# Layer 1 channel attention: computing the query and key norms by a free-axis reduction against transposed weights, with the Gram product copied out on ScalarE

A Trainium2 kernel in raw Bass, reviewed for correctness before it was run.

## The reference

~~~python
import numpy as np
import jax
import jax.numpy as jnp
def _softmax(x, axis=-1):
    return jax.nn.softmax(x, axis=axis)
def _gelu(x):
    return jax.nn.gelu(x, approximate=True)
def _silu(x):
    return jax.nn.silu(x)
def _sigmoid(x):
    return jax.nn.sigmoid(x)
def _layernorm(x, axis=-1, eps=1e-05):
    m = jnp.mean(x, axis=axis, keepdims=True)
    v = jnp.var(x, axis=axis, keepdims=True)
    return (x - m) / jnp.sqrt(v + eps)
def _scatter_add(tgt, idx, src, axis=0):
    return tgt.at[idx].add(src)
def _segment_sum(src, seg, n):
    return jax.ops.segment_sum(src, seg, n)
kernel_name = 'mk_recurrent_d2_jaxref_r8_7746d0'
def setup_inputs(seed: int=0):
    np.random.seed(seed)
    _w = jnp.asarray
    def _L0_attn_setup():
        import jax, jax.numpy as jnp
        import numpy as np
        import math
        D_MODEL = 128
        N_HEADS = 16
        D_K = D_MODEL // N_HEADS
        MAX_REL = 128
        def _rel_bias_matrix(rel_bias, seq_len):
            pos = jnp.arange(seq_len)
            rel = pos[:, None] - pos[None, :]
            idx = jnp.clip(rel, -MAX_REL, MAX_REL) + MAX_REL
            return rel_bias[:, idx]
        key = jax.random.key(seed)
        ks = jax.random.split(key, 10)
        B, S = (2, 256)
        std = 1.0 / math.sqrt(D_MODEL)
        inp = {'x': jax.random.normal(ks[0], (B, S, D_MODEL), dtype=jnp.float32), 'Wq': jax.random.normal(ks[1], (D_MODEL, D_MODEL), dtype=jnp.float32) * std, 'bq': jnp.zeros((D_MODEL,), dtype=jnp.float32), 'Wk': jax.random.normal(ks[2], (D_MODEL, D_MODEL), dtype=jnp.float32) * std, 'bk': jnp.zeros((D_MODEL,), dtype=jnp.float32), 'Wv': jax.random.normal(ks[3], (D_MODEL, D_MODEL), dtype=jnp.float32) * std, 'bv': jnp.zeros((D_MODEL,), dtype=jnp.float32), 'Wo': jax.random.normal(ks[4], (D_MODEL, D_MODEL), dtype=jnp.float32) * std, 'bo': jnp.zeros((D_MODEL,), dtype=jnp.float32), 'rel_bias': jax.random.normal(ks[5], (N_HEADS, 2 * MAX_REL + 1), dtype=jnp.float32) * 0.02}
        return inp
    _L0_attn_in = _L0_attn_setup()
    def _L0_ffn_setup():
        import jax, jax.numpy as jnp
        import numpy as np
        B, S, D, E, H, DO = (4, 256, 128, 8, 512, 128)
        TOP_K = 2
        LN_EPS = 1e-05
        key = jax.random.key(seed)
        ks = jax.random.split(key, 9)
        s = 0.02
        return {'x': jax.random.normal(ks[0], (B, S, D), dtype=jnp.float32), 'W1': jax.random.normal(ks[1], (E, D, H), dtype=jnp.float32) * s, 'b1': jnp.zeros((E, H), dtype=jnp.float32), 'W2': jax.random.normal(ks[2], (E, H, DO), dtype=jnp.float32) * s, 'b2': jnp.zeros((E, DO), dtype=jnp.float32), 'gate_W': jax.random.normal(ks[3], (D, E), dtype=jnp.float32) * s, 'shared_W': jax.random.normal(ks[4], (D, DO), dtype=jnp.float32) * s, 'shared_b': jnp.zeros((DO,), dtype=jnp.float32), 'gamma': jnp.ones((DO,), dtype=jnp.float32), 'beta': jnp.zeros((DO,), dtype=jnp.float32)}
    _L0_ffn_in = _L0_ffn_setup()
    def _L1_attn_setup():
        import jax, jax.numpy as jnp
        import numpy as np
        DIM = 128
        DIM_HEADS = 128
        HEADS = 8
        DHEAD = DIM_HEADS // HEADS
        EPS = 1e-06
        def _l2norm(t, axis=-1):
            n = jnp.sqrt(jnp.sum(t * t, axis=axis, keepdims=True))
            return t / jnp.maximum(n, 1e-12)
        key = jax.random.key(seed)
        k1, k2, k3 = jax.random.split(key, 3)
        x = jax.random.normal(k1, (8, 512, DIM), dtype=jnp.float32)
        norm_weight = jnp.ones((DIM,), dtype=jnp.float32)
        w_qkv = jax.random.normal(k2, (3 * DIM_HEADS, DIM), dtype=jnp.float32) * (1.0 / np.sqrt(DIM))
        temperature = jnp.zeros((HEADS, 1, 1), dtype=jnp.float32)
        w_out = jax.random.normal(k3, (DIM, DIM_HEADS), dtype=jnp.float32) * (1.0 / np.sqrt(DIM_HEADS))
        return {'x': x, 'norm_weight': norm_weight, 'w_qkv': w_qkv, 'temperature': temperature, 'w_out': w_out}
    _L1_attn_in = _L1_attn_setup()
    def _L1_ffn_setup():
        import jax, jax.numpy as jnp
        import numpy as np
        key = jax.random.key(seed)
        ks = jax.random.split(key, 6)
        B, L, D, E = (4, 256, 128, 4)
        H = 4 * D
        x = jax.random.normal(ks[0], (B, L, D), dtype=jnp.float32)
        rW1 = jax.random.normal(ks[1], (D, 2 * D), dtype=jnp.float32) * (2.0 / D) ** 0.5
        rb1 = jnp.zeros((2 * D,), dtype=jnp.float32)
        rW2 = jax.random.normal(ks[2], (2 * D, E), dtype=jnp.float32) * (2.0 / (2 * D)) ** 0.5
        rb2 = jnp.zeros((E,), dtype=jnp.float32)
        We1 = jax.random.normal(ks[3], (E, D, H), dtype=jnp.float32) * (2.0 / D) ** 0.5
        be1 = jnp.zeros((E, H), dtype=jnp.float32)
        We2 = jax.random.normal(ks[4], (E, H, D), dtype=jnp.float32) * (2.0 / H) ** 0.5
        be2 = jnp.zeros((E, D), dtype=jnp.float32)
        return {'x': x, 'rW1': rW1, 'rb1': rb1, 'rW2': rW2, 'rb2': rb2, 'We1': We1, 'be1': be1, 'We2': We2, 'be2': be2}
    _L1_ffn_in = _L1_ffn_setup()
    _d = {'L0_attn_x': _L0_attn_in['x'], 'L0_attn_Wq': _L0_attn_in['Wq'], 'L0_attn_bq': _L0_attn_in['bq'], 'L0_attn_Wk': _L0_attn_in['Wk'], 'L0_attn_bk': _L0_attn_in['bk'], 'L0_attn_Wv': _L0_attn_in['Wv'], 'L0_attn_bv': _L0_attn_in['bv'], 'L0_attn_Wo': _L0_attn_in['Wo'], 'L0_attn_bo': _L0_attn_in['bo'], 'L0_attn_rel_bias': _L0_attn_in['rel_bias'], 'L0_ffn_W1': _L0_ffn_in['W1'], 'L0_ffn_b1': _L0_ffn_in['b1'], 'L0_ffn_W2': _L0_ffn_in['W2'], 'L0_ffn_b2': _L0_ffn_in['b2'], 'L0_ffn_gate_W': _L0_ffn_in['gate_W'], 'L0_ffn_shared_W': _L0_ffn_in['shared_W'], 'L0_ffn_shared_b': _L0_ffn_in['shared_b'], 'L0_ffn_gamma': _L0_ffn_in['gamma'], 'L0_ffn_beta': _L0_ffn_in['beta'], 'L1_attn_norm_weight': _L1_attn_in['norm_weight'], 'L1_attn_w_qkv': _L1_attn_in['w_qkv'], 'L1_attn_temperature': _L1_attn_in['temperature'], 'L1_attn_w_out': _L1_attn_in['w_out'], 'L1_ffn_rW1': _L1_ffn_in['rW1'], 'L1_ffn_rb1': _L1_ffn_in['rb1'], 'L1_ffn_rW2': _L1_ffn_in['rW2'], 'L1_ffn_rb2': _L1_ffn_in['rb2'], 'L1_ffn_We1': _L1_ffn_in['We1'], 'L1_ffn_be1': _L1_ffn_in['be1'], 'L1_ffn_We2': _L1_ffn_in['We2'], 'L1_ffn_be2': _L1_ffn_in['be2']}
    _x0 = _d['L0_attn_x']
    _d['L0_attn_x'] = jax.random.normal(jax.random.fold_in(jax.random.key(seed), 1), (16, 256, 128), dtype=_x0.dtype)
    del _x0
    return _d
def reference(L0_attn_x, L0_attn_Wq, L0_attn_bq, L0_attn_Wk, L0_attn_bk, L0_attn_Wv, L0_attn_bv, L0_attn_Wo, L0_attn_bo, L0_attn_rel_bias, L0_ffn_W1, L0_ffn_b1, L0_ffn_W2, L0_ffn_b2, L0_ffn_gate_W, L0_ffn_shared_W, L0_ffn_shared_b, L0_ffn_gamma, L0_ffn_beta, L1_attn_norm_weight, L1_attn_w_qkv, L1_attn_temperature, L1_attn_w_out, L1_ffn_rW1, L1_ffn_rb1, L1_ffn_rW2, L1_ffn_rb2, L1_ffn_We1, L1_ffn_be1, L1_ffn_We2, L1_ffn_be2):
    def _L0_attn_ref(x, Wq, bq, Wk, bk, Wv, bv, Wo, bo, rel_bias):
        import jax, jax.numpy as jnp
        import numpy as np
        import math
        D_MODEL = 128
        N_HEADS = 16
        D_K = D_MODEL // N_HEADS
        MAX_REL = 128
        def _rel_bias_matrix(rel_bias, seq_len):
            pos = jnp.arange(seq_len)
            rel = pos[:, None] - pos[None, :]
            idx = jnp.clip(rel, -MAX_REL, MAX_REL) + MAX_REL
            return rel_bias[:, idx]
        B, S, _ = x.shape
        def proj(W, b):
            y = x @ W.T + b
            return y.reshape(B, S, N_HEADS, D_K).transpose(0, 2, 1, 3)
        Q, K, V = (proj(Wq, bq), proj(Wk, bk), proj(Wv, bv))
        scores = jnp.einsum('bhqd,bhkd->bhqk', Q, K) / math.sqrt(D_K)
        scores = scores + _rel_bias_matrix(rel_bias, S)[None]
        attn = jax.nn.softmax(scores, axis=-1)
        out = jnp.einsum('bhqk,bhkd->bhqd', attn, V)
        out = out.transpose(0, 2, 1, 3).reshape(B, S, D_MODEL)
        return out @ Wo.T + bo
    def _L0_ffn_ref(x, W1, b1, W2, b2, gate_W, shared_W, shared_b, gamma, beta):
        import jax, jax.numpy as jnp
        import numpy as np
        B, S, D, E, H, DO = (4, 256, 128, 8, 512, 128)
        TOP_K = 2
        LN_EPS = 1e-05
        d = x.shape[-1]
        flat = x.reshape(-1, d)
        n_exp = gate_W.shape[-1]
        probs = jax.nn.softmax(flat @ gate_W, axis=-1)
        topk_w, topk_idx = jax.lax.top_k(probs, TOP_K)
        topk_w = topk_w / topk_w.sum(axis=-1, keepdims=True)
        combine = (jax.nn.one_hot(topk_idx, n_exp, dtype=flat.dtype) * topk_w[..., None]).sum(axis=1)
        out = 0.5 * jax.nn.gelu(flat @ shared_W + shared_b, approximate=False)
        for e in range(n_exp):
            h = jax.nn.gelu(flat @ W1[e] + b1[e], approximate=False)
            out = out + combine[:, e:e + 1] * (h @ W2[e] + b2[e])
        mean = out.mean(axis=-1, keepdims=True)
        var = ((out - mean) ** 2).mean(axis=-1, keepdims=True)
        out = (out - mean) * jax.lax.rsqrt(var + LN_EPS) * gamma + beta
        return out.reshape(*x.shape[:-1], out.shape[-1])
    def _L1_attn_ref(x, norm_weight, w_qkv, temperature, w_out):
        import jax, jax.numpy as jnp
        import numpy as np
        DIM = 128
        DIM_HEADS = 128
        HEADS = 8
        DHEAD = DIM_HEADS // HEADS
        EPS = 1e-06
        def _l2norm(t, axis=-1):
            n = jnp.sqrt(jnp.sum(t * t, axis=axis, keepdims=True))
            return t / jnp.maximum(n, 1e-12)
        b, n, _ = x.shape
        ms = jnp.mean(x * x, axis=-1, keepdims=True)
        xn = x * jax.lax.rsqrt(ms + EPS) * norm_weight
        qkv = jnp.einsum('bnc,oc->bno', xn, w_qkv)
        qkv = qkv.reshape(b, n, 3, HEADS, DHEAD).transpose(2, 0, 3, 4, 1)
        q, k, v = (qkv[0], qkv[1], qkv[2])
        q = _l2norm(q)
        k = _l2norm(k)
        q = q * jnp.exp(temperature)
        sim = jnp.einsum('bhin,bhjn->bhij', q, k)
        attn = jax.nn.softmax(sim, axis=-1)
        out = jnp.einsum('bhij,bhjn->bhin', attn, v)
        out = out.transpose(0, 3, 1, 2).reshape(b, n, HEADS * DHEAD)
        return jnp.einsum('bnc,oc->bno', out, w_out)
    def _L1_ffn_ref(x, rW1, rb1, rW2, rb2, We1, be1, We2, be2):
        import jax, jax.numpy as jnp
        import numpy as np
        E = We1.shape[0]
        top_k = min(2, E)
        rh = jax.nn.gelu(x @ rW1 + rb1, approximate=False)
        router_logits = rh @ rW2 + rb2
        router_probs = jax.nn.softmax(router_logits, axis=-1)
        expert_weights, expert_indices = jax.lax.top_k(router_probs, top_k)
        one_hot = jax.nn.one_hot(expert_indices, E, dtype=x.dtype)
        token_mask = one_hot.sum(axis=2)
        combine_w = (one_hot * expert_weights[..., None]).sum(axis=2)
        out = jnp.zeros_like(x)
        for e in range(E):
            xi = x * token_mask[..., e:e + 1]
            h = jax.nn.gelu(xi @ We1[e] + be1[e], approximate=False)
            yo = h @ We2[e] + be2[e]
            out = out + yo * combine_w[..., e:e + 1]
        return out
    x = L0_attn_x
    xn = _layernorm(x, axis=-1)
    s = _L0_attn_ref(xn, L0_attn_Wq, L0_attn_bq, L0_attn_Wk, L0_attn_bk, L0_attn_Wv, L0_attn_bv, L0_attn_Wo, L0_attn_bo, L0_attn_rel_bias)
    g = _silu(_L0_ffn_ref(xn, L0_ffn_W1, L0_ffn_b1, L0_ffn_W2, L0_ffn_b2, L0_ffn_gate_W, L0_ffn_shared_W, L0_ffn_shared_b, L0_ffn_gamma, L0_ffn_beta))
    x = x + s * g
    xn = _layernorm(x, axis=-1)
    s = _L1_attn_ref(xn, L1_attn_norm_weight, L1_attn_w_qkv, L1_attn_temperature, L1_attn_w_out)
    g = _silu(_L1_ffn_ref(xn, L1_ffn_rW1, L1_ffn_rb1, L1_ffn_rW2, L1_ffn_rb2, L1_ffn_We1, L1_ffn_be1, L1_ffn_We2, L1_ffn_be2))
    x = x + s * g
    return x
_drawn_inputs = setup_inputs
def setup_inputs(seed=0):
    import zlib
    import numpy as np
    out = dict(_drawn_inputs(seed))
    spreads = {'L0_attn_bq': (0.0, 0.8),
     'L0_attn_bk': (0.0, 2.0),
     'L0_attn_bv': (0.0, 0.1),
     'L0_attn_bo': (0.0, 0.1),
     'L0_ffn_b1': (0.0, 0.344),
     'L0_ffn_b2': (0.0, 0.1),
     'L0_ffn_shared_b': (0.0, 0.1),
     'L0_ffn_gamma': (1.0, 0.2),
     'L0_ffn_beta': (0.0, 0.537),
     'L1_attn_norm_weight': (1.0, 0.2),
     'L1_attn_temperature': (0.0, 2.0),
     'L1_ffn_rb1': (0.0, 0.457),
     'L1_ffn_rb2': (0.0, 0.406),
     'L1_ffn_be1': (0.0, 0.754),
     'L1_ffn_be2': (0.0, 0.746)}
    factors = {'L0_attn_rel_bias': 28.051}
    for name, (base, spread) in spreads.items():
        noise = np.random.default_rng([zlib.crc32(name.encode()), seed]).standard_normal(out[name].shape)
        drawn = base * np.exp(spread * noise) if base else spread * noise
        out[name] = jnp.asarray(drawn.astype(out[name].dtype))
    for name, factor in factors.items():
        out[name] = (out[name] * factor).astype(out[name].dtype)
    return out
~~~

## The kernel before

This version passed the check below.

Parts that the change does not touch are left out, as marked.

~~~python
import concourse.bass as bass
from concourse import mybir
from contextlib import ExitStack
import itertools
NB, S, D = 16, 256, 128
P = 128
T = NB * S // P
H0, DK = 16, 8
MAXREL = 128
NREL = 2 * MAXREL + 1
E0, E1, HID = 8, 4, 512
HC = HID // P
H1, DH1 = 8, 16
TS = 256
TOPK = 2
NPAIR = H0 // 2
VSLOT = 16
VPITCH = VSLOT + 2 * (DK + 1)
VCOLS = VSLOT + DK + 1
NSC = 8
NWB = 4
XW = D + 2
TOK = NB * S
EROWS = 4
NOWHERE = 1e6
ND = 3
TA = T // 2
LEAD = 10
OUT_PARTS = ((0, 12), (12, 19), (19, 25), (25, 29), (29, T))
CHUNKS = (((0, 8), (8, 16), (16, 24), (24, T)), ((0, 12), (12, 19), (19, 25), (25, T)))
GATED = ((0,), (1,), (2,), (3, 4))
MID1 = 19
AHEAD = 3
LONE = 11
EARLY = 4
TURN = {0: 0, 1: 1, 2: 2, 3: 3, 5: 4, 6: 5, 7: 6, 8: 7}
TD = ND * S // P
NDJ = ND * E1
NDA = NDJ - 2
def tiles_for(experts, tokens):
    return (tokens * TOPK - experts) // TS + experts
SINGLES = E1 - 1
PAIRS = (TOK - TD * P) * TOPK // TS
NBLK = SINGLES + 2 * PAIRS
NJ0, NJ1 = -(-tiles_for(E0, TOK) // NWB) * NWB, SINGLES + PAIRS
LONELY = (9, 13, 17)
SPANS = ((0, 2), (2, 5), (5, 7))
FIRST = (0, TD)
DENSE = (0, NDJ)
NJA = tiles_for(E0, TA * P)
NJB = tiles_for(E1, (MID1 - TD) * P) + SINGLES
NFULL = LONELY[0]
# ... lines 53 to 63 left out
NPART = 3
LIMITS = E1 + NPART * E1
SHIFTED, NEVER = 100.0, 1000.0
LOOPED = (-(-NJA // NWB), NJ1 // NWB)
NSLOT = max(NJ0, NJ1) * TS
EMPTIES = [-(-n // (P * 4)) for n in (NJ0 * TS, (NBLK + 2) * P)]
WROW = HID + HC * D + HC + D
EXT = 2 * S - 1
RUNS = (3, 2, 1)
NPIECE = max(RUNS)
TERMS = sum(RUNS)
TROWS = TERMS * DK
STK = TROWS + 1
LOADS = 2 * len(RUNS)
NRING = 3
HALF = P // 2
BW = S + P
PACK = (2 * D, D, E0, D, D, 2 * D, D, D, 2 * D, 2, 2 * E1, 5)
WPACK = sum(PACK)
VGS = D + E0 + D
VECTORS = 3 * D + E1
LN_EPS, RMS_EPS = 1e-5, 1e-6
QSCALE = float(DK) ** -0.5
OFF = -1e30
class Steps:
# ... lines 89 to 101 left out
    def leave(self, turns):
        assert self.k == self.per, (self.k, self.per)
        self.base, self.k, self.it = self.base + turns * self.per, 0, None
def staged(stages, lo=0, hi=NB):
    for i in range(lo, hi + max(lag for _, lag in stages)):
        for stage, lag in stages:
# ... lines 108 to 113 left out
def some(ap, at, n):
    return ap[:, at:at + n] if isinstance(at, int) else ap[:, bass.ds(at, n)]
def one(ap, at):
    return ap[:, at, :] if isinstance(at, int) else ap[:, bass.ds(at, 1), :].rearrange("p o d -> p (o d)")
def over(ap, n):
# ... lines 119 to 122 left out
def build(nc, x, wpack, vectors, shb, relb, wcat0, wcat1, out):
    fp32, bf16, i32, u32 = mybir.dt.float32, mybir.dt.bfloat16, mybir.dt.int32, mybir.dt.uint32
    ALU, ACT, AX = mybir.AluOpType, mybir.ActivationFunctionType, mybir.AxisListType
    ext_dram = nc.dram_tensor("ext_dram", [H0, EXT], fp32, kind="Internal").ap()
    extb_dram = nc.dram_tensor("extb_dram", [H0, EXT], bf16, kind="Internal").ap()
    stk_dram = nc.dram_tensor("stk_dram", [NB, 2 * NPIECE, D, S], bf16, kind="Internal").ap()
    xg_dram = [nc.dram_tensor(f"xg_dram{l}", [EMPTIES[l] * P * EROWS, XW], fp32, kind="Internal").ap() for l in range(2)]
    yg_dram = [nc.dram_tensor(f"yg_dram{l}", [TOPK * TOK + (NJ0, NJ1)[l] * TS, D], fp32, kind="Internal").ap() for l in range(2)]
    ctx = ExitStack()
    with ctx:
        def sb(name, shape, dt=fp32):
            return ctx.enter_context(nc.sbuf_tensor(name, shape, dt))
        def sem(name):
            return ctx.enter_context(nc.semaphore(name))
# ... lines 137 to 150 left out
        for n in PACK:
            parts.append(packed[:, at:at + n])
            at += n
        wqk_sb, wv_sb, gate_sb, shw_sb, wo_sb, wqk1_sb, wv1_sb, wo1_sb, rw1_sb, rb1_sb, rw2_sb, cols = parts
        rw2_sb = rw2_sb.rearrange("p (c e) -> p c e", c=2)
        vgs_sb = packed[:, 2 * D:2 * D + VGS]
# ... lines 157 to 164 left out
        empty = sb("empty", [P, EROWS * XW])
        ident = sb("ident", [P, P])
        identb = sb("identb", [P, P], bf16)
        turnb = sb("turnb", [P, P], bf16)
        below = sb("below", [P, P])
        ones = sb("ones", [P, P])
        blockm = sb("blockm", [P, P])
        eidx = sb("eidx", [P, E0])
# ... lines 173 to 226 left out
        qkf, qkr = ([s[:, 0:2 * S].rearrange("p (i s) -> p i s", i=2) for s in scores[0:2]],
                    scores[2][:, 0:2 * S].rearrange("p (i s) -> p i s", i=2))
        pieces = [yyf[:, TOK + u * 3 * S:TOK + (u + 1) * 3 * S].bitcast(bf16).rearrange("p (a s) -> p a s", s=S)
                  for u in range(NRING)]
        take = carve()
        wb = [take(WROW)]
        xg = [take(2 * XW).rearrange("p (s w) -> p s w", s=2) for _ in range(2)]
        take(H0 // 2 * S - WROW - 4 * XW)
        wb += [take(WROW) for _ in range(NWB - 1)]
        hb = [take(HC * TS).rearrange("p (c s) -> p c s", c=HC) for _ in range(2)]
        yb = [take(2 * D).rearrange("p (s d) -> p s d", s=2) for _ in range(2)]
        yid = [take(2).bitcast(i32) for _ in range(NWB)]
        yw = [take(2) for _ in range(NWB)]
        xTd = [biasA[:, :, :].rearrange("p h b -> p (h b)").bitcast(fp32)[:, b * S:(b + 1) * S] for b in range(NB // 2)]
        take = carve(biasT[:, :, :].rearrange("p h b -> p (h b)"), H0 * BW)
        cc = [take(D) for _ in range(2)]
        uu = take(NB * D).rearrange("p (b o) -> p b o", b=NB)
        pr = [take(2 * D) for _ in range(2)]
        x2 = [take(2 * D).rearrange("p (j d) -> p j d", j=2) for _ in range(2)]
        nsq = take(2 * NB).rearrange("p (b k) -> p b k", b=NB)
        rin = take(2 * NB).rearrange("p (b k) -> p b k", b=NB)
        nt1, nt2 = take(2 * NB), take(2 * NB)
        gk = [take(D) for _ in range(2)]
        gm = [take(D) for _ in range(2)]
        at1 = [take(D) for _ in range(2)]
        an = [take(D) for _ in range(2)]
        ms = [take(D) for _ in range(2)]
        ps_ = [take(D) for _ in range(2)]
        nm1 = [take(1) for _ in range(2)]
        sm1 = [take(1) for _ in range(2)]
        rs1 = [take(1) for _ in range(2)]
        wide = [ctx.enter_context(nc.psum_tensor(f"wide{i}", [P, 1024], fp32)) for i in range(4)]
        bank = [wide[i // 2][:, i % 2 * 512:(i % 2 + 1) * 512] for i in range(8)]
        bv_c, nw_c, temp_c = (cols[:, i:i + 1] for i in range(2, 5))
        bqs_c, et_c, bq_c, bk_c = (more[:, i:i + 1] for i in range(4))
        s_x = [sem(f"x{q}_loaded") for q in range(4)]
        s_w0, s_w, s_wf = sem("first_weights_loaded"), sem("weights_loaded"), sem("weights_folded")
# ... lines 264 to 280 left out
        def rows_T(b, u):
            return xTd[b] if b < NB // 2 else yy[:, 1, 2 * b:2 * b + 2, :].rearrange("p k d -> p (k d)")
        def phase_sems(phase, l, names):
            return {n: sem(f"{phase}{l}_{n}") for n in names}
        PRE = ["xs", "T", "xT", "gs", "lg"]
        KEPT_LOGITS = (2 + NB, 2 + 2)
        pre = [phase_sems("pre", 0, PRE + ["sh", "shb", "shg", "qkv", "qkf", "hi", "v", "split", "pieces", "stored0", "stored1", "stored2"]),
               phase_sems("pre", 1, PRE + ["rh1", "rhs"])]
        ROU = ["lgx", "exped", "A", "cum", "kept", "slots", "routed", "scattered", "tail"]
        rou = [phase_sems("route", l, ROU) for l in range(2)]
        MOE = ["W0", "W1", "W2", "W3", "xg0", "xg1", "T", "xT", "up", "gelu", "down", "yb", "y", "ids",
               "stored0", "stored1"]
        moe = [phase_sems("experts", l, MOE) for l in range(2)]
        COM = ["z", "silu", "x1"]
        s_chosen = [sem(f"choices{q}_fetched") for q in range(4)]
        com = [phase_sems("combine", 0, COM + ["stats", "normed"]), phase_sems("combine", 1, COM + ["dense"])]
        s_out = sem("out_stored")
        A0 = phase_sems("attend", 0, ["init", "stk00", "stk01", "stk10", "stk11", "v_sb", "A", "Ared", "mT", "nmT", "M0", "M1", "B", "Sv", "Sa", "Sp", "E", "PV", "oTs",
                                      "To", "on", "Tn", "onT", "wo", "s", "s2"])
        A1 = phase_sems("attend", 1, ["x2", "C", "Cs", "U", "pr", "nn", "nns", "G", "gk", "GT", "gm", "mx", "exp", "rs", "an", "M", "Ms", "Pm", "Ps", "F", "s"])
        NW0, NW = 3, 4
        NEMPTY = EMPTIES
        @block.sync
        def _(sp):
            sp.dma_start(ext_sb[:, S - 1 - MAXREL:S + MAXREL], relb).then_inc(s_relb, 16)
            xv = x.rearrange("(t p) d -> p t d", p=P)
            def load_x(c):
                sp.dma_start(x_sb[:, c * 8:c * 8 + 8, :], xv[:, c * 8:c * 8 + 8, :]).then_inc(s_x[c], 16)
            load_x(0)
            for dst, src in ((packed[:, 0:3 * D], wpack[:, 0:3 * D]),
                             (packed[:, 3 * D:2 * D + VGS], wpack[:, 4 * D:4 * D + E0 + D]),
                             (more[:, 2:4], wpack[:, WPACK - 5:WPACK - 3].rearrange("(h d) i -> d h i", d=DK))):
                sp.dma_start(dst, src).then_inc(s_w0, 16)
            load_x(1)
            load_x(2)
            for dst, src in ((packed[:, 2 * D + VGS:3 * D + VGS], wpack[:, 3 * D:4 * D]),
                             (packed[:, 3 * D + VGS:WPACK], wpack[:, 3 * D + VGS:WPACK]),
                             (vec[:, :], vectors.partition_broadcast(P)), (shb_bc[:, :], shb.partition_broadcast(P))):
# ... lines 319 to 492 left out
        def _(pool):
# ... lines 494 to 500 left out
            st.did(g.iota(sloti[0][:, 0:1], pattern=[[1, 1]], base=0, channel_multiplier=1))
            g.memset(ones[:, :], 1.0).then_inc(s_c, 1)
            st.did(g.memset(empty[:, :], 0.0))
            st.did(g.iota(toki[:, :], pattern=[[P, T]], base=0, channel_multiplier=1))
# ... lines 505 to 528 left out
            pool.wait_ge(s_c, 10)
            g.tensor_copy(identb[:, :], ident[:, :]).then_inc(s_c, 1)
            def normalise(b):
                for j in range(2):
# ... lines 533 to 560 left out
            def follow_second_attention(n):
                half = T - FIRST[1]
                if n < half and n >= LEAD and n % 2 == 0:
                    pool.wait_ge(A1["nns"], 2 + min(NB, n - LEAD + 2))
                elif n >= half + LEAD and n % 2 == 0:
                    pool.wait_ge(A1["s"], 1 + min(NB, (n - half - LEAD) * 3 // 4 + 1))
            def mark_choice(l, k, lo=0, hi=T):
                st.did(g.tensor_scalar(xn_sb[l][:, lo:hi, D], tokf[:, lo:hi], float(k * TOK), None, ALU.add))
# ... lines 569 to 635 left out
        def _(pe):
# ... lines 637 to 670 left out
            def route_pe(l, ne, prefix, total):
# ... lines 672 to 674 left out
                mm(prefix[:, 0:n], below[:, :], rt[3][:, lo:lo + n], start=True, stop=True)
                mm(total[:, 0:n], ones[:, :], rt[3][:, lo:lo + n], start=True, stop=True).then_inc(rou[l]["cum"], 1)
            a = A0
            PA, PB, PO, PX = wide[0:2], wide[2], bank[6], bank[7]
# ... lines 679 to 757 left out
            def project_out(b):
# ... lines 759 to 761 left out
                last.then_inc(a["wo"], 1)
            def attend(b, u, turn, back=2, ahead=True):
                for t in range(NPAIR):
                    if t == 5 and ahead:
# ... lines 766 to 803 left out
            XT, HP, YP = bank[0:2], (bank[2:4], bank[4:6]), bank[6:8]
# ... lines 805 to 812 left out
            def down_rows(m, j, v, n=2):
# ... lines 814 to 816 left out
                for s_ in range(n):
                    for c in range(HC):
                        last = mm(YP[u][:, s_ * D:(s_ + 1) * D], hb[u][:, c, s_ * P:(s_ + 1) * P],
                                  wb[v][:, HID + c * D:HID + (c + 1) * D], start=(c == 0), stop=(c == HC - 1))
                last.then_inc(m["down"], 1)
            def tile_steps(l):
                m = moe[l]
                def transposes(j, u, half, n=2):
                    pe.wait_ge(m[f"xg{u}"], half * 16 + 16)
                    pe.wait_ge(m["xT"], j + 1)
                    for s_ in range(n):
                        last = tr(XT[u][:, s_ * P:(s_ + 1) * P], xg[u][:, s_, 0:D], ident[:, :])
                    last.then_inc(m["T"], 1)
                def up(j, v, fourth, n=2):
# ... lines 831 to 835 left out
                return transposes, up, down
            attend(NB - 1, 1, 0, ahead=False)
            transposes, up, down = tile_steps(0)
            pe.wait_ge(a["Ared"], NB * NPAIR)
# ... lines 840 to 875 left out
            def transpose_normalised(b, u=0, turn=0):
                pe.wait_ge(pre[1]["xs"], b + 1)
                pe.wait_ge(pre[1]["xT"], b + 1 if b == 1 or b >= NB // 2 else b + 2)
                for j in range(2):
                    last = tr(turned_bank(b)[:, j * P:(j + 1) * P], one(xn_sb[1], b * 2 + j)[:, 0:D], ident[:, :])
                last.then_inc(pre[1]["T"], 1)
            def router_hidden(b, u, turn=0):
                pe.wait_ge(pre[1]["xT"], b + 3)
                pe.wait_ge(pre[1]["rhs"], b + 1 if b >= NB // 2 else b + 2)
                for c in range(2):
                    last = mm(hidden_bank(b)[:, c * S:(c + 1) * S], rw1_sb[:, c * P:(c + 1) * P], rows_T(b, u),
                              start=True, stop=True)
                last.then_inc(pre[1]["rh1"], 1)
            def router_logits(b, u, turn=0):
                pe.wait_ge(pre[1]["rhs"], b + 3)
                for j in range(2):
                    at = (b * 2 + j) % TA * E1
                    for c in range(2):
                        last = mm(logit_rows(b // (NB // 2))[:, at:at + E1], rh[u][:, c, j * P:(j + 1) * P],
                                  rw2_sb[:, c, :], start=(c == 0), stop=(c == 1))
                last.then_inc(pre[1]["gs"], 1)
# ... lines 897 to 911 left out
                        router_logits(b - 1, (b - 1) % 2)
                    router_hidden(b, b % 2)
                elif j == NDA - 1:
                    router_logits(NB // 2 - 1, 1)
                if j == 1:
                    pe.wait_ge(moe[0]["y"], NJ0 + 4)
                if j:
                    down_rows(m, j - 1, (j - 1) % NWB)
                if j in TURN and TURN[j] + 3 < NB // 2:
                    transpose_normalised(TURN[j] + 3)
            down_rows(m, NDA - 1, (NDA - 1) % NWB)
            pe.wait_ge(m["gelu"], NDA * 4 + 8)
            pe.wait_ge(pre[1]["lg"], 2 + 1)
            staged([(transpose_normalised, 1), (router_hidden, 2), (router_logits, 3)], NB // 2, NB)
            pe.wait_ge(pre[1]["lg"], 2 + 2)
            for j in (NDA, NDA + 1):
                up_rows(m, j, j % NWB, xTd[j // E1])
            down_rows(m, NDA, NDA % NWB)
            route_pe(1, E1, bank[0], bank[1])
            down_rows(m, NDA + 1, (NDA + 1) % NWB)
            pe.wait_ge(rou[1]["kept"], 1)
            a = A1
            def gram(b, u, turn):
                pe.wait_ge(a["x2"], b + 1)
                pe.wait_ge(a["Cs"], b + 1)
                for j in range(2):
                    last = mm(bank[u][:, 0:D], x2[u][:, j, :], x2[u][:, j, :], start=(j == 0), stop=(j == 1))
                last.then_inc(a["C"], 1)
            def gram_times_weights(b, u, turn):
                pe.wait_ge(a["Cs"], b + 3)
                pe.wait_ge(a["pr"], b + 1)
                mm(bank[2 + u][:, 0:2 * D], cc[u], wqk1_sb[:, :], start=True, stop=True).then_inc(a["U"], 1)
            def norms(b, u, turn):
                pe.wait_ge(a["pr"], b + 3)
                pe.wait_ge(a["nns"], b + 1)
                for k in range(2):
                    last = mm(bank[4 + u][:, k:k + 1], pr[u][:, k * D:(k + 1) * D], ones[:, 0:1], start=True, stop=True)
                last.then_inc(a["nn"], 1)
            staged([(gram, 1), (gram_times_weights, 2), (norms, 3)])
            pe.wait_ge(a["nns"], NB + 2)
            def similarity(b, u, turn):
                pe.wait_ge(a["gk"], b + 1)
                mm(bank[2 + u][:, 0:D], wqk1_sb[:, D:2 * D], one(uu, b), start=True, stop=True).then_inc(a["G"], 1)
            def transpose_similarity(b, u, turn):
                pe.wait_ge(a["gk"], b + 3)
                pe.wait_ge(a["gm"], b + 1)
                tr(bank[4 + u][:, 0:P], gk[u], ident[:, :]).then_inc(a["GT"], 1)
            def weights_times_out(b, u, turn):
                pe.wait_ge(a["an"], b + 3)
                pe.wait_ge(a["Ms"], b + 1)
                mm(bank[6][:, 0:D], an[u], wo1_sb[:, :], start=True, stop=True).then_inc(a["M"], 1)
            def times_values(b, u, turn):
                pe.wait_ge(a["Ms"], b + 2)
                pe.wait_ge(a["Ps"], b + 1)
                mm(bank[1][:, 0:D], wv1_sb[:, :], ms[u], start=True, stop=True).then_inc(a["Pm"], 1)
            def rows_times_all(b, u, turn):
                pe.wait_ge(a["Ps"], b + 2)
                if b:
                    pe.wait_ge(a["s"], b)
                for j in range(2):
                    last = mm(bank[7 * u][:, j * D:(j + 1) * D], rows_T(b, u)[:, j * P:(j + 1) * P], ps_[u], start=True, stop=True)
                last.then_inc(a["F"], 1)
            pe.wait_ge(m["y"], NDJ + 4)
            staged([(similarity, 0), (transpose_similarity, 1), (weights_times_out, 3), (times_values, 4),
                    (rows_times_all, 5)])
            pe.wait_ge(a["s"], NB + 1)
            experts(1, NJ1)
        @block.scalar
        def _(act):
            A = nc.scalar.activation
# ... lines 982 to 985 left out
            for m in moe:
                act.sem_inc(m["gelu"], 8)
            for n, c in (("Cs", 2), ("Ms", 1), ("Ps", 1)):
                act.sem_inc(A1[n], c)
            act.wait_ge(s_c, 11)
            for u in range(2):
                A(kst[u].rearrange("p t s -> p (t s)"), ones[:, 0:1].broadcast_to([P, H0 // 2 * S]), ACT.Copy).then_inc(s_fill, 1)
            act.wait_ge(s_w0, 16 * NW0)
            A(wqk_dh[:, :].rearrange("p (i d h) -> p i d h", i=2, d=DK),
              wqk_sb.rearrange("p (i h d) -> p i d h", i=2, d=DK), ACT.Copy).then_inc(s_act, 1)
            act.wait_ge(s_wf, 1)
            def pre_act():
                m = pre[0]
                def transposed(b, u, turn):
                    act.wait_ge(m["T"], b + 1)
                    act.wait_ge(m["gs"], b + 1)
                    A(xT[u][:, :], bank[u][:, 0:2 * P], ACT.Copy).then_inc(m["xT"], 1)
                def projected(b, u, turn):
                    act.wait_ge(m["qkv"], b + 1)
# ... lines 1005 to 1010 left out
                    if b == 2:
                        act.wait_ge(s_extd, 32)
                    A(pieces[b % NRING][:, 0:6:5, :], qkf[u], ACT.Copy).then_inc(m["hi"], 1)
                def keep_shared(b, u, turn):
                    act.wait_ge(m["v"], b + 3)
                    A(some(sh_sb, b * 2, 2), gated(b)[:, :].rearrange("p (j c) -> p j c", j=2)[:, :, D + E0:VGS], ACT.Copy
                      ).then_inc(m["sh"], 1)
                def shared(b, u, turn):
                    if b < LONE - 1:
                        keep_shared(b, u, turn)
                def shared_at_once(b, u, turn):
                    if b >= LONE - 1:
                        keep_shared(b, u, turn)
                staged([(transposed, 1), (shared, 3), (projected, 2), (shared_at_once, 2)])
            def scale_temperature():
                act.wait_ge(s_w, 16 * NW)
# ... lines 1027 to 1033 left out
            def transposed_again(b, u, turn=0):
                act.wait_ge(pre[1]["T"], b + 1)
                A(rows_T(b, u), turned_bank(b)[:, 0:2 * P], ACT.Copy).then_inc(pre[1]["xT"], 1)
            def hidden(b, u, turn=0):
                act.wait_ge(pre[1]["rh1"], b + 3)
# ... lines 1039 to 1048 left out
            PO, PX = bank[6], bank[7]
            def fetch_values(n, u):
# ... lines 1051 to 1054 left out
                A(bass.AP(tensor=va.tensor, offset=va.offset, ap=[list(va.ap)[0], [VPITCH, 2 * NPAIR], [VCOLS, 2], [1, DK]]),
                  src.rearrange("p k (m v d) -> p (k m) v d", v=2, d=DK), ACT.Copy).then_inc(a["v_sb"], 1)
            def copy_maxima(n, g):
                act.wait_ge(a["mT"], n * 2 + (g + 1))
                if not isinstance(n, int) or n:
                    act.wait_ge(a[f"M{g}"], n * 32)
                A(nmaxT[g][0:H0 // 2, :], PX.bitcast(bf16)[0:H0 // 2, 0:S], ACT.Copy).then_inc(a["nmT"], 1)
            def copy_half(b, half, first=False):
                act.wait_ge(a["PV"], b * 4 + (2 * half + 2))
                if not first:
                    act.wait_ge(a["To"], b + 1)
                A(oT[:, half, :], PO[:, 0:S], ACT.Copy).then_inc(a["oTs"], 1)
            def add_value_bias(b):
                act.wait_ge(a["Tn"], b + 1)
                A(onT, PX[:, 0:2 * P], ACT.Identity, bias=bv_c).then_inc(a["onT"], 1)
            def take_scores(b, t):
                act.wait_ge(a["B"], b * NPAIR + (t + 1))
                if not isinstance(b, int) or b:
                    act.wait_ge(a["PV"], b * 4 + (t // 2 - 3))
                A(scores[t], wide[2][:, :], ACT.Copy).then_inc(a["Sa"], 1)
            def exponentials(b, t):
                if t % 2:
# ... lines 1077 to 1079 left out
                A(scores[t], scores[t], ACT.Exp).then_inc(a["E"], 1)
            def attend_act(b, u, back=2, ahead=True):
                if back:
                    exponentials(b - 1, 7)
# ... lines 1084 to 1164 left out
            experts(0, NJ0)
            staged([(normalised, 0), (transposed_again, 1)], 0, ND)
            normalised(ND)
            for j in range(NDA):
# ... lines 1169 to 1172 left out
                    if b + 3 < NB // 2:
                        transposed_again(b + 3, (b + 3) % 2)
                    if b + 4 < NB // 2:
                        normalised(b + 4)
                if j in (4, 5):
                    normalise_gate(j - 2)
                elif j == 6:
                    silu(0, 2)
                    silu(0, 3)
            staged([(normalised, 0), (transposed_again, 1), (hidden, 2)], NB // 2, NB)
            route_act(1, E1)
            for j in (NDA, NDA + 1):
                gelus(moe[1], j, j % NWB, 16)
            a = A1
            def copy_gram(b, u, turn):
                act.wait_ge(a["C"], b + 3)
                act.wait_ge(a["U"], b + 1)
                A(cc[u], bank[u][:, 0:D], ACT.Copy).then_inc(a["Cs"], 1)
            staged([(copy_gram, 1)])
            def exponents(b, u, turn):
                act.wait_ge(a["mx"], b + 1)
                act.wait_ge(a["an"], b + 1)
                A(at1[u], gm[u], ACT.Exp, bias=nm1[u], accum_out=sm1[u]).then_inc(a["exp"], 1)
            def copy_product(b, u, turn):
                act.wait_ge(a["M"], b + 3)
                act.wait_ge(a["Pm"], b + 1)
                A(ms[u], bank[6][:, 0:D], ACT.Copy).then_inc(a["Ms"], 1)
            def scale_product(b, u, turn):
                act.wait_ge(a["Pm"], b + 3)
                A(ps_[u], bank[1][:, 0:D], ACT.Copy, scale=nw_c).then_inc(a["Ps"], 1)
            staged([(exponents, 2), (copy_product, 3), (scale_product, 4)])
            experts(1, NJ1)
            for q in range(4):
                silu(1, q)
        @block.vector
        def _(dve):
            V = nc.vector
            st = Steps(dve, s_dve)
            for m in pre:
                dve.sem_inc(m["lg"], 2)
                dve.sem_inc(m["gs"], 2)
            dve.sem_inc(pre[0]["v"], 2)
            dve.sem_inc(pre[0]["split"], 4)
            dve.sem_inc(pre[1]["rh1"], 2)
            dve.sem_inc(pre[1]["xT"], 2)
            dve.sem_inc(A0["s"], 1)
            dve.sem_inc(A0["To"], 1)
            for m in moe:
                for n, c in (("xT", 2), ("y", 4), ("ids", 2), ("T", 2), ("up", 4), ("down", 2)):
                    dve.sem_inc(m[n], c)
            for n, c in (("pr", 2), ("nns", 2), ("gk", 2), ("gm", 2), ("s", 1), ("U", 2), ("F", 2), ("C", 2), ("nn", 2),
                         ("GT", 2), ("exp", 2), ("M", 2), ("an", 2), ("Pm", 2)):
                dve.sem_inc(A1[n], c)
            def rsqrt(y, v, t1, t2, shape_i=None):
                yi, vi = y.bitcast(i32), v.bitcast(i32)
                st.link(V.tensor_scalar(t1.bitcast(i32), vi, 1, None, ALU.logical_shift_right))
                st.link(V.tensor_scalar(yi, t1.bitcast(i32), -1.0, float(0x5f3759df), ALU.mult, ALU.add))
                st.did(V.tensor_scalar(t1, v, -0.5, None, ALU.mult))
                st.link(V.tensor_tensor(t2, y, y, ALU.mult))
                st.link(V.tensor_tensor(t2, t2, t1, ALU.mult))
                st.link(V.scalar_tensor_tensor(y, t2, 1.5, y, ALU.add, ALU.mult))
                st.link(V.tensor_tensor(t2, y, y, ALU.mult))
                st.link(V.tensor_tensor(t2, t2, t1, ALU.mult))
                st.link(V.tensor_scalar(t1, t2, 1.5, 2.5, ALU.mult, ALU.add))
                st.link(V.tensor_tensor(t2, t2, t1, ALU.mult))
                st.link(V.scalar_tensor_tensor(y, t2, 1.875, y, ALU.add, ALU.mult))
            def take_stats(src, q):
                for t in range(q * 8, q * 8 + 8):
                    st.did(V.bn_stats(stats[:, t, :], src(t)))
            def finish_stats(done=None, lo=0, hi=T):
                st.sync()
                m0, v0, m1, v1 = (stats[:, lo:hi, i] for i in (1, 2, 4, 5))
                va, ta, tb, mn, rs, rr = (x_[:, lo:hi] for x_ in (var, tmpa, tmpb, mean, rstd, rrms))
                st.did(V.tensor_tensor(tb, m0, m1, ALU.subtract))
                st.did(V.tensor_tensor(ta, m0, m1, ALU.add))
# ... lines 1248 to 1251 left out
                st.link(V.tensor_scalar(tb, va, 1.0 / D, LN_EPS, ALU.mult, ALU.add))
                rsqrt(rs, tb, ta, rr)
                if done:
                    dve.sem_inc(done, 1)
            def reduce_maxima(n, t, early=None):
# ... lines 1257 to 1260 left out
                V.tensor_reduce(nmax[:, :, 2 * place(t):2 * place(t) + 2].rearrange("p c e -> p e c"),
                                into[:, :].rearrange("p (e c k) -> p e c k", e=2, c=2),
                                AX.X, ALU.max, negate=True).then_inc(A0["Ared"], 1)
            def pre_dve(l, ne):
                m = pre[l]
# ... lines 1266 to 1285 left out
                def first_maxima(b, u, turn):
                    if b >= NB - EARLY:
                        reduce_maxima(0, b - (NB - EARLY), wide[2])
                staged([(logits, 3), (split, 3), (first_maxima, 3)])
            def router_logits(h):
                lo, hi = h * T // 2, (h + 1) * T // 2
# ... lines 1292 to 1302 left out
            def route_shift(l):
                ne = (E0, E1)[l]
                logit = lg[:, :, 0:ne]
                dve.wait_ge(pre[l]["lg"], KEPT_LOGITS[l])
                st.link(V.reduce_max((pk[0], tmpa)[l][:, :], logit, AX.X))
                if l:
                    V.tensor_tensor(by_token(rt[0], l), logit, over(tmpa[:, :], ne), ALU.subtract).then_inc(rou[l]["lgx"], 1)
            def route_probabilities(l):
                ne = (E0, E1)[l]
                e0 = by_token(rt[0], l)
                dve.wait_ge(rou[l]["exped"], 1)
                st.link(V.reduce_sum(tmpb[:, :], e0, AX.X))
                st.link(V.reciprocal(tmpb[:, :], tmpb[:, :]))
                st.link(V.tensor_tensor(e0, e0, over(tmpb[:, :], ne), ALU.mult))
            def route_rest(l):
                logit, e1 = lg[:, :, 0:(E0, E1)[l]], by_token(rt[1], l)
                st.link(V.scalar_tensor_tensor(e1, by_token(hot[0], l), OFF, logit, ALU.mult, ALU.add))
                st.link(V.reduce_max((pk[1] if l == 0 else tmpa)[:, :], e1, AX.X))
            def route_match(l, k):
                ne = (E0, E1)[l]
# ... lines 1323 to 1327 left out
            def route_first(l, k):
                ne = (E0, E1)[l]
                e0, e2 = by_token(rt[0], l), by_token(rt[2], l)
                hotk = by_token(hot[k], l)
                st.link(V.tensor_reduce(tmpb[:, :], e2, AX.X, ALU.min))
                st.link(V.tensor_tensor(hotk, mid(eidx[:, E0 - ne:E0], T), over(tmpb[:, :], ne), ALU.is_equal))
                if l:
# ... lines 1335 to 1510 left out
            dve.wait_ge(s_w, 16 * NW)
            V.tensor_scalar(wqk1_sb[:, :], wqk1_sb[:, :], nw_c, None, ALU.mult).then_inc(s_wf, 1)
            a = A0
            def add_bias(b, t):
# ... lines 1515 to 1535 left out
            def route_first_layer(b, t):
# ... lines 1537 to 1570 left out
                else:
                    route_rows()
            def attend_dve(b, back=2, ahead=True, part=None):
                for t in range(NPAIR):
                    if t % 2:
# ... lines 1576 to 1750 left out
            add_gated(3)
            row_stats(2)
            keep_dense(7)
            row_stats(3)
            finish_half(1, com[0]["x1"])
            keep_dense(8)
            keep_dense(9)
            router_logits(0)
            a = A1
            xn1 = xn_sb[1]
            def scale_rows(b, u, name, used):
                dve.wait_ge(a[used], b + 1)
                for j in range(2):
                    t = b * 2 + j
                    last = V.tensor_scalar(x2[u][:, j, :], xn1[:, t, 0:D], rrms[:, t:t + 1], None, ALU.mult)
                last.then_inc(a[name], 1)
            def products(b, u, turn):
                dve.wait_ge(a["U"], b + 3)
                dve.wait_ge(a["nn"], b + 1)
                V.tensor_copy(one(uu, b), bank[2 + u][:, 0:D])
                V.tensor_tensor(pr[u], bank[2 + u][:, 0:2 * D], wqk1_sb[:, :], ALU.mult).then_inc(a["pr"], 1)
            def keep_norms(b, u, turn):
                dve.wait_ge(a["nn"], b + 3)
                V.tensor_copy(one(nsq, b), bank[4 + u][:, 0:2]).then_inc(a["nns"], 1)
            dve.wait_ge(pre[1]["xs"], 2)
            dve.wait_ge(s_act, 2)
            st.link(V.tensor_tensor(tmpa[:, :], rstd[:, :], rstd[:, :], ALU.mult))
            st.link(V.tensor_tensor(tmpa[:, :], tmpa[:, :], var[:, :], ALU.mult))
            st.link(V.tensor_scalar(var[:, :], tmpa[:, :], 1.0 / D, RMS_EPS, ALU.mult, ALU.add))
            rsqrt(rrms[:, :], var[:, :], tmpa[:, :], tmpb[:, :])
            for b in range(2):
                scale_rows(b, b, "x2", "C")
            router_logits(1)
            route_shift(1)
            route_probabilities(1)
            for k in range(TOPK):
                if k:
                    route_rest(1)
                route_match(1, k)
                route_first(1, k)
            route_chosen(1)
            route_weights(1)
# ... lines 1793 to 1799 left out
            def next_rows(b, u, turn):
                if b >= 2:
                    scale_rows(b, u, "x2", "C")
                if b == 3:
                    count_pairs()
# ... lines 1805 to 1822 left out
                elif b == 13:
                    keep_rows()
            staged([(next_rows, 0), (products, 2), (keep_norms, 3)])
            dve.wait_ge(a["nns"], NB + 2)
            nf, rf = nsq.rearrange("p b k -> p (b k)"), rin.rearrange("p b k -> p (b k)")
            st.link(V.tensor_scalar(nf, nf, 1e-24, None, ALU.max))
            rsqrt(rf, nf, nt1, nt2)
# ... lines 1830 to 1832 left out
            def scale_by_keys(b, u, turn):
                dve.wait_ge(a["G"], b + 1)
                dve.wait_ge(a["GT"], b + 1)
                V.tensor_scalar(gk[u], bank[2 + u][:, 0:D], inverse_norm(b, 1), None, ALU.mult).then_inc(a["gk"], 1)
            def scale_by_queries(b, u, turn):
                dve.wait_ge(a["GT"], b + 3)
                dve.wait_ge(a["exp"], b + 1)
                V.scalar_tensor_tensor(gm[u], bank[4 + u][:, 0:P], inverse_norm(b, 0), blockm[:, :], ALU.mult,
                                       ALU.add).then_inc(a["gm"], 1)
                dve.wait_ge(a["gm"], b + 3)
                V.tensor_reduce(nm1[u], gm[u], AX.X, ALU.max, negate=True).then_inc(a["mx"], 1)
            def normalise_weights(b, u, turn):
                dve.wait_ge(a["exp"], b + 3)
                V.reciprocal(rs1[u], sm1[u]).then_inc(a["rs"], 1)
                dve.wait_ge(a["rs"], b + 1)
                dve.wait_ge(a["M"], b + 1)
                V.tensor_scalar(an[u], at1[u], rs1[u], None, ALU.mult).then_inc(a["an"], 1)
            def keep_result1(b, u, turn):
                dve.wait_ge(a["F"], b + 3)
# ... lines 1852 to 1854 left out
                last.then_inc(a["s"], 1)
            staged([(scale_by_keys, 0), (scale_by_queries, 1), (normalise_weights, 2), (keep_result1, 5)])
            experts(1, NJ1)
            def gate_and_add(q):
# ... lines 1859 to 1869 left out
def kernel(**inputs):
# ... lines 1871 to 1899 left out
    for name, a in host:
        a = _np.ascontiguousarray(a)
        arrays[f"in_{name}"] = a
        args.append(nc.dram_tensor(f"in_{name}", a.shape, _mybir.dt.from_np(a.dtype), kind="ExternalInput").ap())
    args.append(nc.dram_tensor("out_x", (TOK, D), _mybir.dt.float32, kind="ExternalOutput").ap())
# ... lines 1905 to 1908 left out
~~~

## The change

The squared norms of the query and key channels were a column sum over partitions, which took a TensorE matmul of `pr` against `ones` and a round trip from VectorE. The new version computes the product already transposed, as `wqk1_sb` half by `cc[u]`, and multiplies it by weights transposed once into `wqkT`. VectorE then finishes the norms with one `reduce_sum` along the free axis. The copy of the query product into `uu` moves to ScalarE, so VectorE does less per batch and TensorE loses a stage.

~~~diff
--- before.py
+++ after.py
@@ -241,8 +241,9 @@
         take = carve(biasT[:, :, :].rearrange("p h b -> p (h b)"), H0 * BW)
         cc = [take(D) for _ in range(2)]
         uu = take(NB * D).rearrange("p (b o) -> p b o", b=NB)
         pr = [take(2 * D) for _ in range(2)]
+        wqkT = take(2 * D)
         x2 = [take(2 * D).rearrange("p (j d) -> p j d", j=2) for _ in range(2)]
         nsq = take(2 * NB).rearrange("p (b k) -> p b k", b=NB)
         rin = take(2 * NB).rearrange("p (b k) -> p b k", b=NB)
         nt1, nt2 = take(2 * NB), take(2 * NB)
@@ -296,9 +297,9 @@
         com = [phase_sems("combine", 0, COM + ["stats", "normed"]), phase_sems("combine", 1, COM + ["dense"])]
         s_out = sem("out_stored")
         A0 = phase_sems("attend", 0, ["init", "stk00", "stk01", "stk10", "stk11", "v_sb", "A", "Ared", "mT", "nmT", "M0", "M1", "B", "Sv", "Sa", "Sp", "E", "PV", "oTs",
                                       "To", "on", "Tn", "onT", "wo", "s", "s2"])
-        A1 = phase_sems("attend", 1, ["x2", "C", "Cs", "U", "pr", "nn", "nns", "G", "gk", "GT", "gm", "mx", "exp", "rs", "an", "M", "Ms", "Pm", "Ps", "F", "s"])
+        A1 = phase_sems("attend", 1, ["x2", "C", "Cs", "U", "pr", "uu", "nns", "WT", "G", "gk", "GT", "gm", "mx", "exp", "rs", "an", "M", "Ms", "Pm", "Ps", "F", "s"])
         NW0, NW = 3, 4
         NEMPTY = EMPTIES
         @block.sync
         def _(sp):
@@ -926,8 +927,11 @@
             pe.wait_ge(pre[1]["lg"], 2 + 2)
             for j in (NDA, NDA + 1):
                 up_rows(m, j, j % NWB, xTd[j // E1])
             down_rows(m, NDA, NDA % NWB)
+            for k in range(2):
+                last = tr(bank[2][:, k * D:(k + 1) * D], wqk1_sb[:, k * D:(k + 1) * D], ident[:, :])
+            last.then_inc(A1["WT"], 1)
             route_pe(1, E1, bank[0], bank[1])
             down_rows(m, NDA + 1, (NDA + 1) % NWB)
             pe.wait_ge(rou[1]["kept"], 1)
             a = A1
@@ -938,17 +942,16 @@
                     last = mm(bank[u][:, 0:D], x2[u][:, j, :], x2[u][:, j, :], start=(j == 0), stop=(j == 1))
                 last.then_inc(a["C"], 1)
             def gram_times_weights(b, u, turn):
                 pe.wait_ge(a["Cs"], b + 3)
+                pe.wait_ge(a["uu"], b + 1)
+                mm(bank[2 + u][:, 0:D], cc[u], wqk1_sb[:, 0:D], start=True, stop=True)
                 pe.wait_ge(a["pr"], b + 1)
-                mm(bank[2 + u][:, 0:2 * D], cc[u], wqk1_sb[:, :], start=True, stop=True).then_inc(a["U"], 1)
-            def norms(b, u, turn):
-                pe.wait_ge(a["pr"], b + 3)
-                pe.wait_ge(a["nns"], b + 1)
                 for k in range(2):
-                    last = mm(bank[4 + u][:, k:k + 1], pr[u][:, k * D:(k + 1) * D], ones[:, 0:1], start=True, stop=True)
-                last.then_inc(a["nn"], 1)
-            staged([(gram, 1), (gram_times_weights, 2), (norms, 3)])
+                    last = mm(bank[4 + u][:, k * D:(k + 1) * D], wqk1_sb[:, k * D:(k + 1) * D], cc[u], start=True, stop=True)
+                last.then_inc(a["U"], 1)
+            staged([(gram, 1), (gram_times_weights, 2)])
+            pe.wait_ge(a["uu"], NB + 2)
             pe.wait_ge(a["nns"], NB + 2)
             def similarity(b, u, turn):
                 pe.wait_ge(a["gk"], b + 1)
                 mm(bank[2 + u][:, 0:D], wqk1_sb[:, D:2 * D], one(uu, b), start=True, stop=True).then_inc(a["G"], 1)
@@ -1187,9 +1190,14 @@
             def copy_gram(b, u, turn):
                 act.wait_ge(a["C"], b + 3)
                 act.wait_ge(a["U"], b + 1)
                 A(cc[u], bank[u][:, 0:D], ACT.Copy).then_inc(a["Cs"], 1)
-            staged([(copy_gram, 1)])
+            def copy_product_rows(b, u, turn):
+                act.wait_ge(a["U"], b + 3)
+                A(one(uu, b), bank[2 + u][:, 0:D], ACT.Copy).then_inc(a["uu"], 1)
+            act.wait_ge(a["WT"], 1)
+            A(wqkT, bank[2][:, 0:2 * D], ACT.Copy)
+            staged([(copy_gram, 1), (copy_product_rows, 2)])
             def exponents(b, u, turn):
                 act.wait_ge(a["mx"], b + 1)
                 act.wait_ge(a["an"], b + 1)
                 A(at1[u], gm[u], ACT.Exp, bias=nm1[u], accum_out=sm1[u]).then_inc(a["exp"], 1)
@@ -1219,9 +1227,9 @@
             dve.sem_inc(A0["To"], 1)
             for m in moe:
                 for n, c in (("xT", 2), ("y", 4), ("ids", 2), ("T", 2), ("up", 4), ("down", 2)):
                     dve.sem_inc(m[n], c)
-            for n, c in (("pr", 2), ("nns", 2), ("gk", 2), ("gm", 2), ("s", 1), ("U", 2), ("F", 2), ("C", 2), ("nn", 2),
+            for n, c in (("pr", 2), ("nns", 2), ("gk", 2), ("gm", 2), ("s", 1), ("U", 2), ("F", 2), ("C", 2), ("uu", 2),
                          ("GT", 2), ("exp", 2), ("M", 2), ("an", 2), ("Pm", 2)):
                 dve.sem_inc(A1[n], c)
             def rsqrt(y, v, t1, t2, shape_i=None):
                 yi, vi = y.bitcast(i32), v.bitcast(i32)
@@ -1765,14 +1773,13 @@
                     last = V.tensor_scalar(x2[u][:, j, :], xn1[:, t, 0:D], rrms[:, t:t + 1], None, ALU.mult)
                 last.then_inc(a[name], 1)
             def products(b, u, turn):
                 dve.wait_ge(a["U"], b + 3)
-                dve.wait_ge(a["nn"], b + 1)
-                V.tensor_copy(one(uu, b), bank[2 + u][:, 0:D])
-                V.tensor_tensor(pr[u], bank[2 + u][:, 0:2 * D], wqk1_sb[:, :], ALU.mult).then_inc(a["pr"], 1)
+                dve.wait_ge(a["nns"], b + 1)
+                V.tensor_tensor(pr[u], bank[4 + u][:, 0:2 * D], wqkT, ALU.mult).then_inc(a["pr"], 1)
             def keep_norms(b, u, turn):
-                dve.wait_ge(a["nn"], b + 3)
-                V.tensor_copy(one(nsq, b), bank[4 + u][:, 0:2]).then_inc(a["nns"], 1)
+                dve.wait_ge(a["pr"], b + 3)
+                V.reduce_sum(one(nsq, b), pr[u].rearrange("p (k c) -> p k c", k=2), AX.X).then_inc(a["nns"], 1)
             dve.wait_ge(pre[1]["xs"], 2)
             dve.wait_ge(s_act, 2)
             st.link(V.tensor_tensor(tmpa[:, :], rstd[:, :], rstd[:, :], ALU.mult))
             st.link(V.tensor_tensor(tmpa[:, :], tmpa[:, :], var[:, :], ALU.mult))
~~~

## The check

The check is the build for the chip, then a run in the instruction-level simulator with its race detector on. The run must end, and the outputs must be finite and agree with the reference within bounds. The ways it can end:

A. it passes
B. a data race: two accesses to the same memory (SBUF, PSUM or DRAM) that nothing orders, a PSUM bank conflict among them
C. a semaphore race: a wait that different increments can meet, or an increment or clear that is not ordered with a wait and can change what the wait sees
D. deadlock or hang: instructions wait on each other for ever, whether the build finds the cycle, the simulator stops, or the run times out
E. NaN or inf turns up in an output or on the way
F. wrong values: finite, but they differ from the reference by more than the check allows
G. a read of memory that was never written or still holds another tile's data, or an access out of bounds
H. the build refuses the kernel: no space, an operand or instruction that the hardware rules do not allow, or a check of the builder such as low-precision accumulation
I. the chip stops the program with an error

## The review, before the run

**Algebra.** The old code formed U = C·W and summed U∘W over partitions. The new bank holds `wqk1_sb[:, k*D:(k+1)*D]`ᵀ·C, with output channel on partitions and input channel on the free axis. `wqkT` holds the same weight half transposed. The free-axis sum of their product is Σ W[c,o]·(WᵀC)[o,c], the same number because C = XᵀX. `one(nsq, b)` is [P, 2] and the input view is [P, 2, 128], so the reduction over `AX.X` fits. `uu` is still C·Wq. Everything is fp32.

**Space.** In the `biasT` carve, `cc`, `uu`, `pr` and `x2` take 3328 words, the norm buffers 128, the six pairs 1536 and the scalars 6, which makes 4998. With `wqkT` it is 5254, against `H0 * BW` = 6144. The old sum already rules out a bf16 carve of 3072 words. Layer 0's readers of `biasT` finished before PE reaches the transposes, because PE has run every PV and waited on `Ared`.

**Transposes into `bank[2]`.** The last user is dense tile 10, whose up matmuls write `HP[0] = bank[2:4]` and whose GELUs read it on ScalarE. The transposes follow `down_rows(m, NDA, ...)`, which needs all four GELU chunks, so those reads are over. Tile 11 uses banks 4 and 5, `route_pe` banks 0 and 1, and the down rows 6 and 7. The VectorE fold of `wqk1_sb` precedes `attend_dve`, and PE has since waited for `Ared` and `lg` increments issued after it.

**`wqkT`: the least trusted place.** `A(wqkT, bank[2][:, 0:2 * D], ACT.Copy)` carries no increment. ScalarE is strict FIFO, and `copy_gram(0)` follows it and increments `Cs`. PE waits `Cs >= 3` before overwriting `bank[2]`. VectorE reads `wqkT` only after `U >= 3`, which PE raises after that wait. The passing version leaned on the same rule: its `tensor_copy` into `uu` had no increment and was covered by the next VectorE op's `pr`.

**Counts.**
- `uu` starts at 2 and gains 16. `pe.wait_ge(a["uu"], b + 1)` at b = 2 asks for 3, so batch 0 has left `bank[2]`. The final wait is 18, the total.
- `pr` starts at 2. PE's `b + 1` protects `bank[4 + u]` from the multiply of batch b − 2. VectorE's `b + 3` orders the reduction after its own product.
- `nns` starts at 2. `b + 1` in `products` protects `pr[u]` until `keep_norms(b - 2)` is done.
- `U` fires on the last of three matmuls. `copy_gram` waits `b + 1` before refilling `cc[u]`; both consumers wait `b + 3`.
- `WT` is one increment and one wait. `nn` is gone from the names, the seeding loop and every visible wait; a use in omitted lines would fail the build.
- Seeding `uu` from VectorE and raising it from ScalarE matches the existing pattern of `exp`. ScalarE's increments are causally later.

**Deadlock.** From ScalarE, `WT` needs nothing later than GELU 10, which ScalarE issues before its wait. On PE, `gram_times_weights(b)` needs ScalarE's copy of batch b − 2. That copy needs `U` of b − 2 and, by program order, `copy_gram(b - 1)`, whose gram PE issues two trips earlier. VectorE's `products(b)` needs only `U` and its own older reduction. No cycle appears. Pool's pacing on `nns` still reaches 18.

**PSUM.** In this stage ScalarE reads banks 0–3 and VectorE banks 4–5, each fenced from PE. As the Trainium skill's PSUM page states, a starting matmul clears the bank's written bits but not its data, so the two 128-column results per bank survive. The multiply takes one PSUM and one SBUF input. Later, `similarity` reuses banks 2–3 after `uu >= 18`, and `transpose_similarity` reuses 4–5 after `nns >= 18`.

Chances: A 87%, B 4%, C 2%, D 2%, E 1%, F 1%, G 1%, H 2%, I 0%.

Forecast: A

## The result

The version passed the check. It also gave the right result on a Trainium2 chip.

## Which parts matter

Each of these was run through the same check:

- the change without its part at lines 1191 to 1191 (from `staged([(copy_gram, 1)])`) of the kernel before: deadlocked ("DeadlockException: Deadlock detected! / simulate(): machine quiescent with 17 timeline(s) still parked — deadlock: /   core 0 I-2380: parked on SemWait { wait: SyncWait { sync_type: semaphore, id: 240, ant_name: Some("attend1_nns"), wait_mode: sem_ge_imm, wait_value: Some(4), wait_reg: None }, receive_overhead_ns: 8 }")

## Why

The riskiest place is the transposed weight tile. `A(wqkT, bank[2][:, 0:2 * D], ACT.Copy)` raises no semaphore. Its order comes from its place in the ScalarE program:

- Before it, `act.wait_ge(a["WT"], 1)` holds it until PE has made both transposes.
- After it comes `copy_gram(0)`, which takes `Cs` from the seed 2 to 3.
- PE's `pe.wait_ge(a["Cs"], b + 3)` at b = 0 asks for that 3, so the first matmul into `bank[2]` comes later.
- VectorE multiplies by `wqkT` only after `dve.wait_ge(a["U"], b + 3)`, and PE raises that third `U` after the `Cs` wait.

Placing the copy after the `staged` call would have removed both guards: `bank[2]` could be overwritten before the copy read it, and VectorE could multiply by a tile not yet filled. That placement was not run.

The run with a part left out puts back `staged([(copy_gram, 1)])`. The `WT` wait, the copy to `wqkT` and every `uu` increment then vanish, so `uu` stays at its seed of 2.

In PE's order, trip 4 of `staged` issues `gram(3)` and then `gram_times_weights(2)`. That second step waits for `uu` >= 3, and the increment that would meet it, from `copy_product_rows(0)` on ScalarE, no longer exists. `U` stops at 2 + 2 = 4.

In VectorE's order, trip 4 is `next_rows(4)`, `products(2)`, `keep_norms(1)`. `products(2)` waits for `U` >= 5, so `keep_norms(1)` is never reached and `nns` stops at 3.

The reported waiter wants `attend1_nns` at 4. Pool's `2 + min(NB, n - LEAD + 2)` gives 4 at n = 10, which fits. The other printed wait for 4 is in `products(3)`, behind the blocked `products(2)`. On that reading Pool waits for VectorE, VectorE for PE, and PE for a missing ScalarE increment; the tool line does not name the engine. With the part in place, `uu` gains 16, reaches 18, and meets `pe.wait_ge(a["uu"], NB + 2)`.

Reuse in flight is closed by the counts:

- `bank[2 + u]`: `uu` >= b + 1 means the copy for batch b − 2 is done.
- `bank[4 + u]`: `pr` >= b + 1 means VectorE's multiply for batch b − 2 is done.
- `pr[u]`: `nns` >= b + 1 means the reduction of batch b − 2 is done.
- `cc[u]`: `copy_gram(b)` waits for `U` >= b + 1, and `U` is raised by the last of the three matmuls that read `cc[u]`. Raising it on the first would have let VectorE's `products(b)` read `bank[4 + u]` before the other two had written it (not run).

The numbers hold because the new bank has output channels on partitions and input channels on the free axis. `wqkT` has that same layout, so `reduce_sum` over `AX.X` gives Σ W[c,o]·(CW)[c,o] with C symmetric. Multiplying by the untransposed `wqk1_sb` would give finite, wrong norms (not run).

The carve holds 5254 words of 6144, and the build accepted it.

The evidence does not isolate the copy to `wqkT` from the `uu` copies, because one part holds both and the deadlock comes first. It also does not show the individual `pr`, `nns` and `U` waits to be necessary.

## On a chip

The version did give the right result on a Trainium2 chip, so no open point showed itself there. One right run does not prove every ordering: the copy to `wqkT` has no increment of its own and rests on ScalarE's order. The Trainium skill's page "PSUM — Partial Sum Buffer" calls that engine's queue strict FIFO, while its VectorE page measures stale reads between consecutive instructions on one engine, so a direct increment and wait would rest on less.

## The review in hindsight

The forecast was right. The deciding step was following the unsignalled copy through `copy_gram(0)` to PE's "`Cs >= 3`", and then the `uu` count: "`pe.wait_ge(a["uu"], b + 1)` at b = 2 asks for 3". That is where PE must stop, by count, in the run without the ScalarE part, although the tool line printed shows only a waiter on `nns`.

One step is thin. The review says "Tile 11 uses banks 4 and 5" but does not say what frees those banks for the new products in `bank[4 + u]`. PE's `down_rows(m, NDA + 1, ...)` sits before the attention stage, and by the review's own account of the down rows it needs that tile's GELUs, so the hand-over from tile 11 holds.

The review also justified the unsignalled copy partly by the earlier version's unsignalled `tensor_copy` into `uu`. That is a precedent, not an argument; the FIFO order and the `Cs` wait are what carry it.

## What to carry to other kernels

When a copy moves from one engine to another, count its semaphore from the seed to the last wait and find the first batch that needs a real increment; here that was the third batch, b = 2, and removing the ScalarE part that holds the increments deadlocked the kernel. For an instruction without an increment, name the later instruction on the same engine whose increment covers it, and check that every reader of its result and every overwriter of its source waits on that one, directly or through another engine's increment that follows such a wait. A reported waiter can stand several engines away from the missing increment, so follow the chain back in code order.
